# First version of a four-layer conditional residual stack: adapter-sorted token routing, fp16 hi/lo weight and activation splitting, and a hand-synchronised five-engine software pipeline

A Trainium2 kernel in raw Bass, reviewed for correctness before it was run.

## The reference

~~~python
import numpy as np
import jax
import jax.numpy as jnp
def _softmax(x, axis=-1):
    return jax.nn.softmax(x, axis=axis)
def _gelu(x):
    return jax.nn.gelu(x, approximate=True)
def _silu(x):
    return jax.nn.silu(x)
def _sigmoid(x):
    return jax.nn.sigmoid(x)
def _layernorm(x, axis=-1, eps=1e-05):
    m = jnp.mean(x, axis=axis, keepdims=True)
    v = jnp.var(x, axis=axis, keepdims=True)
    return (x - m) / jnp.sqrt(v + eps)
def _scatter_add(tgt, idx, src, axis=0):
    return tgt.at[idx].add(src)
def _segment_sum(src, seg, n):
    return jax.ops.segment_sum(src, seg, n)
kernel_name = 'mk_cond_resid_d4_seqx_r4_d2e8c6'
def setup_inputs(seed: int=0):
    np.random.seed(seed)
    _w = jnp.asarray
    def _rec_inputs():
        import jax
        import jax.numpy as jnp
        _rk = jax.random.key(seed)
        x = -7.109e-05 + 0.9999 * jax.random.normal(jax.random.fold_in(_rk, 1), (64, 64, 1024), jnp.float32)
        _lenS = 64 - jax.random.randint(jax.random.fold_in(_rk, 7), (64,), 0, max(1, 64 // 4) + 1, jnp.int32)
        _lenS2 = 64 - jax.random.randint(jax.random.fold_in(_rk, 8), (64,), 0, max(1, 64 // 4) + 1, jnp.int32)
        itok_B_0_15 = jax.random.randint(jax.random.fold_in(_rk, 11), (64,), 0, 16, jnp.int32)
        itok_B_0_2 = jax.random.randint(jax.random.fold_in(_rk, 12), (64,), 0, 3, jnp.int32)
        itok_B_0_7 = jax.random.randint(jax.random.fold_in(_rk, 13), (64,), 0, 8, jnp.int32)
        return (x, itok_B_0_15, itok_B_0_2, itok_B_0_7)
    x, itok_B_0_15, itok_B_0_2, itok_B_0_7 = _rec_inputs()
    def _L0_cond_setup():
        import jax, jax.numpy as jnp
        import numpy as np
        B, C, T = (64, 64, 1024)
        S, D = (16, 64)
        key = jax.random.key(seed)
        k1, k2, k3 = jax.random.split(key, 3)
        x = jax.random.normal(k1, (B, C, T), dtype=jnp.float32)
        condition = jax.random.randint(k2, (B,), 0, S, dtype=jnp.int64)
        bound = float(np.sqrt(6.0 / C))
        weights = jax.random.uniform(k3, (S, C, D), dtype=jnp.float32, minval=-bound, maxval=bound)
        return {'x': x, 'condition': condition, 'weights': weights}
    _L0_cond_all = _L0_cond_setup()
    _L0_cond_in = {k: v for k, v in _L0_cond_all.items() if k in ('weights',)}
    del _L0_cond_all
    def _L1_cond_setup():
        import jax, jax.numpy as jnp
        import numpy as np
        B, S, D_IN, D_OUT = (4, 512, 1024, 1024)
        R, NUM_LABELERS = (32, 5)
        LORA_SCALING = 16 / 32
        key = jax.random.key(seed)
        k1, k2, k3, k4, k5 = jax.random.split(key, 5)
        x = jax.random.normal(k1, (B, S, D_IN), dtype=jnp.float32)
        labeler_index = jax.random.randint(k2, (B,), 0, NUM_LABELERS, dtype=jnp.int64)
        W = jax.random.normal(k3, (D_OUT, D_IN), dtype=jnp.float32) * 0.02
        lora_A = jax.random.normal(k4, (NUM_LABELERS, D_IN, R), dtype=jnp.float32) * 0.02
        lora_B_w = jax.random.normal(k5, (D_OUT, R), dtype=jnp.float32) * 0.02
        return {'x': x, 'labeler_index': labeler_index, 'W': W, 'lora_A': lora_A, 'lora_B_w': lora_B_w}
    _L1_cond_all = _L1_cond_setup()
    _L1_cond_in = {k: v for k, v in _L1_cond_all.items() if k in ('W', 'lora_A', 'lora_B_w')}
    del _L1_cond_all
    def _L2_cond_setup():
        import jax, jax.numpy as jnp
        import numpy as np
        MAX_LORAS = 16
        IN, OUT = (1024, 1024)
        B, S = (8, 512)
        key = jax.random.key(seed)
        k1, k2, k3 = jax.random.split(key, 3)
        x = jax.random.normal(k1, (B, S, IN), dtype=jnp.float32)
        adapter_ids = jax.random.randint(k2, (B,), 0, MAX_LORAS)
        weight = jax.random.normal(k3, (MAX_LORAS, OUT, IN), dtype=jnp.float32) * 0.02
        return {'x': x, 'adapter_ids': adapter_ids, 'weight': weight}
    _L2_cond_all = _L2_cond_setup()
    _L2_cond_in = {k: v for k, v in _L2_cond_all.items() if k in ('weight',)}
    del _L2_cond_all
    def _L3_cond_setup():
        import jax, jax.numpy as jnp
        import numpy as np
        TOP_K = 2
        LANG_BIAS = 5.0
        SCALING = 32.0 / 16.0
        LANGUAGE_PAD_ID = -1
        key = jax.random.key(seed)
        ks = jax.random.split(key, 6)
        B, T, D, O, E, R = (4, 512, 1024, 1024, 8, 16)
        x = jax.random.normal(ks[0], (B, T, D), dtype=jnp.float32)
        language_ids = jax.random.randint(ks[1], (B,), 0, E).astype(jnp.int64)
        W = jax.random.normal(ks[2], (O, D), dtype=jnp.float32) * (1.0 / np.sqrt(D))
        Wr = jax.random.normal(ks[3], (E, D), dtype=jnp.float32) * (1.0 / np.sqrt(D))
        A = jax.random.normal(ks[4], (E, R, D), dtype=jnp.float32) * (1.0 / np.sqrt(D))
        Bm = jax.random.normal(ks[5], (O, R), dtype=jnp.float32) * 0.0
        Bm = jnp.broadcast_to(Bm, (E, O, R)) + jax.random.normal(ks[5], (E, O, R), dtype=jnp.float32) * 0.02
        return {'x': x, 'language_ids': language_ids, 'W': W, 'Wr': Wr, 'A': A, 'B': Bm}
    _L3_cond_all = _L3_cond_setup()
    _L3_cond_in = {k: v for k, v in _L3_cond_all.items() if k in ('W', 'Wr', 'A', 'B')}
    del _L3_cond_all
    return {'x': x, 'itok_B_0_15': itok_B_0_15, 'itok_B_0_2': itok_B_0_2, 'itok_B_0_7': itok_B_0_7, 'L0_cond_weights': _L0_cond_in['weights'], 'L1_cond_W': _L1_cond_in['W'], 'L1_cond_lora_A': _L1_cond_in['lora_A'], 'L1_cond_lora_B_w': _L1_cond_in['lora_B_w'], 'L2_cond_weight': _L2_cond_in['weight'], 'L3_cond_W': _L3_cond_in['W'], 'L3_cond_Wr': _L3_cond_in['Wr'], 'L3_cond_A': _L3_cond_in['A'], 'L3_cond_B': _L3_cond_in['B']}
def reference(x, itok_B_0_15, itok_B_0_2, itok_B_0_7, L0_cond_weights, L1_cond_W, L1_cond_lora_A, L1_cond_lora_B_w, L2_cond_weight, L3_cond_W, L3_cond_Wr, L3_cond_A, L3_cond_B):
    import jax
    import jax.numpy as jnp
    def _L0_cond_ref(x, condition, weights):
        import jax, jax.numpy as jnp
        import numpy as np
        B, C, T = (64, 64, 1024)
        S, D = (16, 64)
        W = weights[condition]
        return jnp.einsum('bct,bcd->bdt', x, W)
    def _L1_cond_ref(x, labeler_index, W, lora_A, lora_B_w):
        import jax, jax.numpy as jnp
        import numpy as np
        B, S, D_IN, D_OUT = (4, 512, 1024, 1024)
        R, NUM_LABELERS = (32, 5)
        LORA_SCALING = 16 / 32
        base = jnp.einsum('bsi,oi->bso', x, W)
        labelers_A = lora_A[labeler_index]
        low = jnp.einsum('bsi,bir->bsr', x, labelers_A)
        delta = jnp.einsum('bsr,or->bso', low, lora_B_w) * LORA_SCALING
        return base + delta
    def _L2_cond_ref(x, adapter_ids, weight):
        import jax, jax.numpy as jnp
        import numpy as np
        MAX_LORAS = 16
        IN, OUT = (1024, 1024)
        B, S = (8, 512)
        w = weight[adapter_ids]
        return jnp.einsum('bsi,boi->bso', x, w)
    def _L3_cond_ref(x, language_ids, W, Wr, A, B):
        import jax, jax.numpy as jnp
        import numpy as np
        TOP_K = 2
        LANG_BIAS = 5.0
        SCALING = 32.0 / 16.0
        LANGUAGE_PAD_ID = -1
        base = jnp.einsum('btd,od->bto', x, W)
        E = Wr.shape[0]
        logits = jnp.einsum('btd,ed->bte', x.astype(jnp.float32), Wr.astype(jnp.float32))
        expert_targets = language_ids
        valid = expert_targets >= 0
        tgt = jnp.where(valid, expert_targets, 0)
        bias = jax.nn.one_hot(tgt, E, dtype=logits.dtype) * LANG_BIAS
        bias = jnp.where(valid[:, None], bias, 0.0)
        logits = logits + bias[:, None, :]
        topw, topi = jax.lax.top_k(logits, TOP_K)
        weights = jax.nn.softmax(topw, axis=-1)
        gates = jnp.sum(jax.nn.one_hot(topi, E, dtype=weights.dtype) * weights[..., None], axis=-2)
        gates = gates.astype(x.dtype)
        h = jnp.einsum('btd,erd->bter', x, A)
        lora_out = jnp.einsum('bter,bte,eor->bto', h, gates, B)
        return base + SCALING * lora_out
    x = x + _L0_cond_ref(x, itok_B_0_15, L0_cond_weights)
    x = x + _L1_cond_ref(x, itok_B_0_2, L1_cond_W, L1_cond_lora_A, L1_cond_lora_B_w)
    x = x + _L2_cond_ref(x, itok_B_0_15, L2_cond_weight)
    x = x + _L3_cond_ref(x, itok_B_0_7, L3_cond_W, L3_cond_Wr, L3_cond_A, L3_cond_B)
    return x
_drawn_inputs = setup_inputs
def setup_inputs(seed=0):
    import zlib
    import numpy as np
    out = dict(_drawn_inputs(seed))
    spreads = {}
    factors = {}
    for name, (base, spread) in spreads.items():
        noise = np.random.default_rng([zlib.crc32(name.encode()), seed]).standard_normal(out[name].shape)
        drawn = base * np.exp(spread * noise) if base else spread * noise
        out[name] = jnp.asarray(drawn.astype(out[name].dtype))
    for name, factor in factors.items():
        out[name] = (out[name] * factor).astype(out[name].dtype)
    return out
~~~

## The kernel

A first version; none has passed the check yet.

The kernel sorts the 64 batch rows by adapter id on the chip, pairs them into 32 tiles of 128 rows, and runs all four residual layers per tile without returning to DRAM. Large matmuls use fp16 high and low parts in three passes, with power-of-two scales derived from row or tensor maxima. Each layer-2 adapter is loaded and split once, when the sorted order first reaches it, into one of two slots. Explicit semaphores overlap the layer-3 work of one tile with layers 1 and 2 of the next.

~~~python
from contextlib import ExitStack
import concourse.bass as bass
from concourse import mybir
ALU = mybir.AluOpType
ACT = mybir.ActivationFunctionType
F32 = mybir.dt.float32
F16 = mybir.dt.float16
I32 = mybir.dt.int32
U32 = mybir.dt.uint32
X = mybir.AxisListType.X
ABSMAX = bass.bass_isa.ReduceOp.absmax
P = 128
EXPONENT = 0x7F800000
HI, LO = 0, 1
PASSES = [(HI, HI), (HI, LO), (LO, HI)]
TOP = 14
SCALE_MAX = 2.0 ** 60
WCHUNK = 2048
def cond_stack_kernel(nc, x, ids, W0, W1, A1, B1, W2, W3, A3, B3, shape_consts, out):
    B, C, D = x.shape
    NT = B * C // P
    K = D // P
    R1 = B1.shape[0]
    NL = A1.shape[2] // R1
    N1 = A1.shape[2]
    NE = A3.shape[2] - P
    N3 = A3.shape[2]
    RE = P // NE
    WN = K * D
    BANK = 512
    HALVES = D // BANK
    assert 2 * C == P and NT * 2 == B
    with ExitStack() as ctx:
        def sb(name, shape, dt):
            return ctx.enter_context(nc.sbuf_tensor(name, shape, dt))
        def ps(name, shape, dt):
            return ctx.enter_context(nc.psum_tensor(name, shape, dt))
        def sem(name):
            return ctx.enter_context(nc.semaphore(name))
        w1 = sb("w1", [P, 2, WN], F16)
        w3 = sb("w3", [P, 2, WN], F16)
        w2 = sb("w2", [P, 2 * 2 * WN], F16)
        raw = sb("raw", [P, WN], F32)
        a1 = sb("a1", [P, 2, K * N1], F16)
        a3 = sb("a3", [P, 2, K * N3], F16)
        b1 = sb("b1", [R1, D], F32)
        b3 = sb("b3", [P, D], F32)
        w0 = sb("w0", [P, P], F32)
        xs = sb("xs", [P, 4, D], F32)
        xin, x1, x2, x3 = (xs[:, i, :] for i in range(4))
        parts = sb("parts", [P, 2, D], F16)
        xT = [sb(f"x{n}T", [P, 2, K, P], F16) for n in (1, 2, 3)]
        identh = sb("identh", [P, P], F16)
        consts = sb("consts", [P, P + B + 1], F32)
        ident, iotar, iotac = consts[:, 0:P], consts[0:B, P:P + B], consts[0:B, P + B:P + B + 1]
        iotae = consts[:, P:P + NE]
        ones = sb("ones", [1, P], F32)
        rowmax = sb("rowmax", [P, 3], F32)
        expo = sb("expo", [P, 3], F32)
        flip = sb("flip", [P, 3], F32)
        scale = sb("scale", [P, 3], F32)
        unscale = sb("unscale", [P, 3], F32)
        inv3 = sb("inv3", [P, 1], F32)
        NW = 6
        W1_, A1_, W3_, A3_, SLOT = 0, 1, 2, 3, 4
        wmax = sb("wmax", [P, 2], F32)
        wall = sb("wall", [P, 2], F32)
        wexpo = sb("wexpo", [P, 1], F32)
        wflip = sb("wflip", [P, 1], F32)
        wscale = sb("wscale", [P, NW], F32)
        winv = sb("winv", [P, NW], F32)
        winvtop = sb("winvtop", [P, NW], F32)
        c1 = sb("c1", [P, 1], F32)
        c3 = sb("c3", [P, 1], F32)
        w2inv = sb("w2inv", [P, 3], F32)
        lowm = sb("lowm", [P, R1, NL], F32)
        low = sb("low", [P, R1], F32)
        lowT = sb("lowT", [R1, P], F32)
        logits = sb("logits", [P, NE], F32)
        top8 = sb("top8", [P, 8], F32)
        topi = sb("topi", [P, 8], U32)
        topf = sb("topf", [P, 8], F32)
        nmax = sb("nmax", [P, 1], F32)
        g = sb("g", [P, 4], F32)
        gates = sb("gates", [P, 2, NE], F32)
        hg = sb("hg", [P, P], F32)
        hgT = sb("hgT", [P, P], F32)
        vals = sb("vals", [B, 4], F32)
        keycol = sb("keycol", [B, 1], F32)
        pos = sb("pos", [B, 1], F32)
        keyrow = sb("keyrow", [B, B], F32)
        idrow = sb("idrow", [B, B], I32)
        idrowf = sb("idrowf", [B, B], F32)
        idcol = sb("idcol", [B, 3], I32)
        before = sb("before", [B, B], F32)
        perm1h = sb("perm1h", [B, B], F32)
        srt = sb("srt", [1, 4, B], F32)
        new = sb("new", [1, B], F32)
        zrow = sb("zrow", [1, B], F32)
        rank = sb("rank", [1, B], F32)
        parity = sb("parity", [1, B], F32)
        VARIANT, N_1, N_2, R_1, R_2, AD_1, AD_2, SL_1, SL_2, NCTL = range(10)
        ctlf = sb("ctlf", [1, NCTL, NT + 1], F32)
        ctl = sb("ctl", [1, NCTL, NT + 1], I32)
        batch = sb("batch", [1, B], I32)
        tok = sb("tok", [P, 3, NT], F32)
        notslot = sb("notslot", [P, NT], F32)
        lmask = sb("lmask", [P, NT, NL], F32)
        lbias = sb("lbias", [P, NT, NE], F32)
        w0id = sb("w0id", [1, B], I32)
        a1raw = xs[:, 1:4, :].rearrange("p a d -> p (a d)")[:, 0:K * N1]
        a3raw = xs[:, 1:4, :].rearrange("p a d -> p (a d)")[:, K * N1:K * (N1 + N3)]
        w3raw = w2[:, 2 * WN:4 * WN].bitcast(F32)
        psY = ps("psY", [P, D], F32)
        psZ = ps("psZ", [P, D], F32)
        psT = ps("psT", [P, 2, K, P], F16)
        psS = ps("psS", [P, BANK], F32)
        psU = ps("psU", [P, BANK], F32)
        ids_loaded = sem("ids_loaded")
        small_loaded = sem("small_loaded")
        a_loaded = sem("a_loaded")
        w1_loaded = sem("w1_loaded")
        w3_loaded = sem("w3_loaded")
        w2_loaded = sem("w2_loaded")
        x_loaded = sem("x_loaded")
        w0_loaded = sem("w0_loaded")
        stored = sem("stored")
        consts_ready = sem("consts_ready")
        keys_ready = sem("keys_ready")
        sorted_done = sem("sorted_done")
        ctl_ready = sem("ctl_ready")
        tok_done = sem("tok_done")
        route_chain = sem("route_chain")
        wmax_ready = sem("wmax_ready")
        wall_ready = sem("wall_ready")
        wscale_ready = sem("wscale_ready")
        whi_ready = sem("whi_ready")
        wlo_ready = sem("wlo_ready")
        wprep_chain = sem("wprep_chain")
        fixed_hi, fixed_lo = sem("fixed_hi"), sem("fixed_lo")
        tile_whi = sem("tile_whi")
        tile_wlo = sem("tile_wlo")
        l0_done, l1_done, l2_done, l3_done = (sem(f"l{n}_done") for n in range(4))
        la1_done, la3_done = sem("la1_done"), sem("la3_done")
        xT_done = [sem(f"x{n}T_done") for n in (1, 2, 3)]
        lowT_done, hgT_done = sem("lowT_done"), sem("hgT_done")
        x_ready = [sem(f"x{n}_ready") for n in (1, 2, 3)]
        scale_ready = [sem(f"scale{n}_ready") for n in (1, 2, 3)]
        lo_ready = [sem(f"lo{n}_ready") for n in (1, 2, 3)]
        hi_ready = [sem(f"hi{n}_ready") for n in (1, 2, 3)]
        xT_copied = [sem(f"x{n}T_copied") for n in (1, 2, 3)]
        low_masked, low_ready, lowT_copied = sem("low_masked"), sem("low_ready"), sem("lowT_copied")
        top_ready, exp_ready, hg_ready, hgT_copied = (
            sem(n) for n in ("top_ready", "exp_ready", "hg_ready", "hgT_copied"))
        out_ready = sem("out_ready")
        scale_chain = [sem(f"scale{n}_chain") for n in (1, 2, 3)]
        gate_chain = sem("gate_chain")
        FIXED = [(a1raw, K * N1, a1, A1_), (a3raw, K * N3, a3, A3_), (raw, WN, w1, W1_), (w3raw, WN, w3, W3_)]
        NCHUNK = WN // WCHUNK
        FIXED_CHUNKS = sum(-(-n // WCHUNK) for _, n, _, _ in FIXED)
        block = ctx.enter_context(nc.Block())
        @block.sync
        def _(sp):
            def load_x(u, batch_of):
                if not (isinstance(u, int) and u == 0):
                    sp.wait_ge(x_ready[0], u)
                for h in range(2):
                    b = batch_of(h)
                    rows = slice(h * C, h * C + C)
                    sp.dma_start(xin[rows, :], x[bass.ds(b, 1)].rearrange("b c d -> (b c) d")
                                 ).then_inc(x_loaded, 16)
            def load_w0(u, adapter_of):
                for h in range(2):
                    rows = slice(h * C, h * C + C)
                    sp.dma_start(w0[rows, rows], W0[bass.ds(adapter_of(h), 1)].rearrange("a c d -> (a c) d")
                                 ).then_inc(w0_loaded, 16)
            def tile_loads(u):
                load_x(u, lambda h: sp.value_load(batch[0:1, bass.ds(2 * u + h, 1)], min_val=0, max_val=B - 1))
                load_w0(u, lambda h: sp.value_load(w0id[0:1, bass.ds(2 * u + h, 1)], min_val=0, max_val=W2.shape[0] - 1))
            def load_adapter(u, which):
                flag, r, ad = ((N_1, R_1, AD_1), (N_2, R_2, AD_2))[which]
                n = sp.value_load(ctl[0:1, flag, bass.ds(u, 1)], min_val=0, max_val=1)
                prior = sp.value_load(ctl[0:1, r, bass.ds(u, 1)], min_val=0, max_val=W2.shape[0] - 1)
                a = sp.value_load(ctl[0:1, ad, bass.ds(u, 1)], min_val=0, max_val=W2.shape[0] - 1)
                with sp.If(n > 0):
                    sp.wait_ge(whi_ready, prior * NCHUNK)
                    sp.wait_ge(wlo_ready, prior * NCHUNK)
                    sp.dma_start(raw[:, :], W2[bass.ds(a, 1)].rearrange("a p n -> (a p) n")).then_inc(w2_loaded, 16)
            def store(u):
                sp.wait_ge(out_ready, u + 1)
                for h in range(2):
                    b = sp.value_load(batch[0:1, bass.ds(2 * u + h, 1)], min_val=0, max_val=B - 1)
                    sp.dma_start(out[bass.ds(b, 1)].rearrange("b c d -> (b c) d"), x3[h * C:h * C + C, :]
                                 ).then_inc(stored, 16)
            for n in range(3):
                sp.dma_start(idcol[:, n:n + 1], ids[n].rearrange("(b o) -> b o", o=1)).then_inc(ids_loaded, 16)
            sp.dma_start(idrow[:, :], ids[0].partition_broadcast(B)).then_inc(ids_loaded, 16)
            sp.dma_start(consts[:, :], shape_consts).then_inc(ids_loaded, 16)
            sp.dma_start(a1raw, A1.rearrange("p k n -> p (k n)")).then_inc(a_loaded, 16)
            sp.dma_start(a3raw, A3.rearrange("p k n -> p (k n)")).then_inc(a_loaded, 16)
            sp.dma_start(raw[:, :], W1).then_inc(w1_loaded, 16)
            sp.dma_start(w3raw, W3).then_inc(w3_loaded, 16)
            sp.dma_start(b1[:, :], B1).then_inc(small_loaded, 16)
            sp.dma_start(b3[:, :], B3).then_inc(small_loaded, 16)
            sp.wait_ge(ctl_ready, 1)
            sp.wait_ge(consts_ready, 1)
            tile_loads(0)
            sp.wait_ge(fixed_hi, FIXED_CHUNKS)
            sp.wait_ge(fixed_lo, FIXED_CHUNKS)
            load_adapter(0, 0)
            load_adapter(0, 1)
            tile_loads(1)
            load_adapter(1, 0)
            load_adapter(1, 1)
            with sp.Fori(1, NT - 1) as t:
                tile_loads(t + 1)
                load_adapter(t + 1, 0)
                store(t - 1)
                load_adapter(t + 1, 1)
            store(NT - 2)
            store(NT - 1)
            sp.wait_ge(stored, 32 * NT)
        @block.gpsimd
        def _(pool):
            def over_partitions(c):
                pool.wait_ge(wmax_ready, 1)
                pool.wait_ge(wmax_ready, c + 1)
                nc.gpsimd.partition_all_reduce(wall[:, 0:1], wmax[:, 0:1], P, ABSMAX).then_inc(wall_ready, 1)
            for c in range(len(FIXED)):
                over_partitions(c)
            with pool.Fori(0, NT) as t:
                for which in range(2):
                    flag, r = ((N_1, R_1), (N_2, R_2))[which]
                    n = pool.value_load(ctl[0:1, flag, bass.ds(t, 1)], min_val=0, max_val=1)
                    prior = pool.value_load(ctl[0:1, r, bass.ds(t, 1)], min_val=0, max_val=NT)
                    with pool.If(n > 0):
                        over_partitions(prior + len(FIXED))
        @block.scalar
        def _(act):
            def high_parts(src, dst, n, scale_ap, done):
                for c in range(0, n, WCHUNK):
                    m = min(n, c + WCHUNK)
                    nc.scalar.activation(dst(c, m), src[:, c:m], ACT.Copy, scale=scale_ap).then_inc(done, 1)
            def new_adapter(u, which):
                flag, r, sl = ((N_1, R_1, SL_1), (N_2, R_2, SL_2))[which]
                n = act.value_load(ctl[0:1, flag, bass.ds(u, 1)], min_val=0, max_val=1)
                prior = act.value_load(ctl[0:1, r, bass.ds(u, 1)], min_val=0, max_val=NT)
                slot = act.value_load(ctl[0:1, sl, bass.ds(u, 1)], min_val=0, max_val=1)
                with act.If(n > 0):
                    act.wait_ge(wscale_ready, prior + (len(FIXED) + 1))
                    high_parts(raw, lambda c, m: w2[:, bass.ds(slot * (2 * WN) + c, m - c)], WN,
                               wscale[:, bass.ds(slot + SLOT, 1)], whi_ready)
            def new_adapters(u):
                new_adapter(u, 0)
                new_adapter(u, 1)
                act.drain().then_inc(tile_whi, 1)
            def high_part(n, u):
                act.wait_ge(scale_ready[n], u + 1)
                nc.scalar.activation(parts[:, HI, :], (x1, x2, x3)[n], ACT.Copy, scale=scale[:, n:n + 1]
                                     ).then_inc(hi_ready[n], 1)
            def copy_transposed(n, u):
                act.wait_ge(xT_done[n], u + 1)
                nc.scalar.copy(xT[n][:, HI], psT[:, HI])
                nc.scalar.copy(xT[n][:, LO], psT[:, LO]).then_inc(xT_copied[n], 1)
            def copy_lowT(u):
                act.wait_ge(lowT_done, u + 1)
                nc.scalar.copy(lowT[:, :], psU[0:R1, 0:P]).then_inc(lowT_copied, 1)
            def copy_hgT(u):
                act.wait_ge(hgT_done, u + 1)
                nc.scalar.copy(hgT[:, :], psU[:, 0:P]).then_inc(hgT_copied, 1)
            def gate_exp(u):
                act.wait_ge(top_ready, u + 1)
                nc.scalar.activation(g[:, 0:1], top8[:, 1:2], ACT.Exp, bias=nmax[:, 0:1]).then_inc(exp_ready, 1)
            def tile_step(t, first, last):
                if not first:
                    copy_transposed(2, t - 1)
                copy_lowT(t)
                act.wait_ge(*((xT_done[0], 1) if first else (xT_done[2], t)))
                high_part(1, t)
                if not first:
                    gate_exp(t - 1)
                copy_transposed(1, t)
                if not last:
                    high_part(0, t + 1)
                if not first:
                    copy_hgT(t - 1)
                if not last:
                    copy_transposed(0, t + 1)
                high_part(2, t)
                if not last:
                    new_adapters(t + 1)
            for i, (src, n, dst, col) in enumerate(FIXED):
                act.wait_ge(wscale_ready, i + 1)
                high_parts(src, lambda c, m, d=dst: d[:, HI, c:m], n, wscale[:, col:col + 1], fixed_hi)
            act.wait_ge(ctl_ready, 1)
            new_adapters(0)
            high_part(0, 0)
            copy_transposed(0, 0)
            tile_step(0, True, False)
            with act.Fori(1, NT - 1) as t:
                tile_step(t, False, False)
            tile_step(NT - 1, False, True)
            copy_transposed(2, NT - 1)
            gate_exp(NT - 1)
            copy_hgT(NT - 1)
        @block.vector
        def _(dve):
            def scale_from(maxima, e, f, chain, base):
                nc.vector.tensor_scalar(f.bitcast(I32), maxima.bitcast(I32), EXPONENT, EXPONENT,
                                        ALU.bitwise_and, ALU.bitwise_xor).then_inc(chain, 1)
                nc.vector.tensor_scalar(e.bitcast(I32), maxima.bitcast(I32), EXPONENT, None,
                                        ALU.bitwise_and).then_inc(chain, 1)
                dve.wait_ge(chain, base + 2)
            WLINKS = 4
            def weight_scale(c, col, src):
                nc.vector.tensor_reduce(wmax[:, 0:1], src, X, ALU.max, apply_absolute_value=True
                                        ).then_inc(wmax_ready, 1)
                dve.wait_ge(wall_ready, c + 1)
                base = c * WLINKS
                scale_from(wall[:, 0:1], wexpo[:, :], wflip[:, :], wprep_chain, base)
                at = col if isinstance(col, slice) else bass.ds(col, 1)
                nc.vector.tensor_scalar(winv[:, at], wexpo[:, :], 2.0 ** TOP / SCALE_MAX, 2.0 ** -TOP,
                                        ALU.max, ALU.mult).then_inc(wprep_chain, 1)
                nc.vector.tensor_scalar(winvtop[:, at], wexpo[:, :], 2.0 ** TOP / SCALE_MAX, 2.0 ** (-2 * TOP),
                                        ALU.max, ALU.mult).then_inc(wprep_chain, 1)
                nc.vector.tensor_scalar(wscale[:, at], wflip[:, :], 2.0 ** (TOP - 1), SCALE_MAX,
                                        ALU.mult, ALU.min).then_inc(wscale_ready, 1)
            def low_parts(c, src, hi, lo, n, scale_ap, hi_done, hi_base, lo_done):
                dve.wait_ge(wprep_chain, c * WLINKS + WLINKS)
                dve.wait_ge(wscale_ready, c + 1)
                for i, c in enumerate(range(0, n, WCHUNK)):
                    m = min(n, c + WCHUNK)
                    dve.wait_ge(hi_done, hi_base + i + 1)
                    nc.vector.scalar_tensor_tensor(out=lo(c, m), in0=src[:, c:m], scalar=scale_ap, in1=hi(c, m),
                                                   op0=ALU.mult, op1=ALU.subtract).then_inc(lo_done, 1)
            def adapter_event(u, which, body):
                flag, r, sl = ((N_1, R_1, SL_1), (N_2, R_2, SL_2))[which]
                n = dve.value_load(ctl[0:1, flag, bass.ds(u, 1)], min_val=0, max_val=1)
                prior = dve.value_load(ctl[0:1, r, bass.ds(u, 1)], min_val=0, max_val=NT)
                slot = dve.value_load(ctl[0:1, sl, bass.ds(u, 1)], min_val=0, max_val=1)
                with dve.If(n > 0):
                    body(prior, slot)
            def adapter_scale(prior, slot):
                dve.wait_ge(w2_loaded, (prior + 1) * 16)
                weight_scale(prior + len(FIXED), slot + SLOT, raw[:, :])
            def adapter_low(prior, slot):
                low_parts(prior + len(FIXED), raw, lambda c, m: w2[:, bass.ds(slot * (2 * WN) + c, m - c)],
                          lambda c, m: w2[:, bass.ds(slot * (2 * WN) + (WN + c), m - c)], WN,
                          wscale[:, bass.ds(slot + SLOT, 1)], whi_ready, prior * NCHUNK, wlo_ready)
            def adapter_both(prior, slot):
                adapter_scale(prior, slot)
                adapter_low(prior, slot)
            def new_adapters(u):
                adapter_event(u, 0, adapter_low)
                adapter_event(u, 1, adapter_both)
                dve.drain().then_inc(tile_wlo, 1)
            ROWLINKS = (4, 6, 5)
            def split_rows(n, u):
                src = (x1, x2, x3)[n]
                base = u * ROWLINKS[n]
                dve.wait_ge(x_ready[n], u + 1)
                nc.vector.tensor_reduce(rowmax[:, n:n + 1], src, X, ALU.max, apply_absolute_value=True
                                        ).then_inc(scale_chain[n], 1)
                dve.wait_ge(scale_chain[n], base + 1)
                e, f = expo[:, n:n + 1], flip[:, n:n + 1]
                scale_from(rowmax[:, n:n + 1], e, f, scale_chain[n], base + 1)
                nc.vector.tensor_scalar(scale[:, n:n + 1], f, 2.0 ** (TOP - 1), SCALE_MAX,
                                        ALU.mult, ALU.min).then_inc(scale_ready[n], 1)
                if n == 1:
                    nc.vector.tensor_tensor(w2inv[:, 0:1], winvtop[:, SLOT:SLOT + 1], notslot[:, bass.ds(u, 1)],
                                            ALU.mult).then_inc(scale_chain[n], 1)
                    dve.wait_ge(scale_chain[n], base + 4)
                    nc.vector.scalar_tensor_tensor(out=w2inv[:, 1:2], in0=winvtop[:, SLOT + 1:SLOT + 2],
                                                   scalar=tok[:, 2, bass.ds(u, 1)], in1=w2inv[:, 0:1],
                                                   op0=ALU.mult, op1=ALU.add).then_inc(scale_chain[n], 1)
                    dve.wait_ge(scale_chain[n], base + 5)
                by = (winvtop[:, W1_:W1_ + 1], w2inv[:, 1:2], winvtop[:, W3_:W3_ + 1])[n]
                nc.vector.tensor_scalar(unscale[:, n:n + 1], e, 2.0 ** TOP / SCALE_MAX, by,
                                        ALU.max, ALU.mult).then_inc(scale_chain[n], 1)
                if n == 2:
                    nc.vector.tensor_scalar(inv3[:, :], e, 2.0 ** TOP / SCALE_MAX, winvtop[:, A3_:A3_ + 1],
                                            ALU.max, ALU.mult).then_inc(scale_chain[n], 1)
                dve.wait_ge(hi_ready[n], u + 1)
                dve.wait_ge(scale_ready[n], u + 1)
                dve.wait_ge(scale_chain[n], base + ROWLINKS[n])
                nc.vector.scalar_tensor_tensor(out=parts[:, LO, :], in0=src, scalar=scale[:, n:n + 1],
                                               in1=parts[:, HI, :], op0=ALU.mult, op1=ALU.subtract
                                               ).then_inc(lo_ready[n], 1)
            def make_x1(u):
                dve.wait_ge(l0_done, u + 1)
                nc.vector.tensor_tensor(x1, psZ[:, :], xin, ALU.add).then_inc(x_ready[0], 1)
                split_rows(0, u)
            def make_x2(u):
                dve.wait_ge(l1_done, u + 1)
                nc.vector.scalar_tensor_tensor(out=x2, in0=psY[:, :], scalar=unscale[:, 0:1], in1=x1,
                                               op0=ALU.mult, op1=ALU.add).then_inc(x_ready[1], 1)
                split_rows(1, u)
            def make_x3(u, first):
                dve.wait_ge(l2_done, u + 1)
                if not first:
                    dve.wait_ge(stored, u * 32)
                nc.vector.scalar_tensor_tensor(out=x3, in0=psZ[:, :], scalar=unscale[:, 1:2], in1=x2,
                                               op0=ALU.mult, op1=ALU.add).then_inc(x_ready[2], 1)
                split_rows(2, u)
            def make_out(u):
                dve.wait_ge(l3_done, u + 1)
                nc.vector.scalar_tensor_tensor(out=x3, in0=psY[:, :], scalar=unscale[:, 2:3], in1=x3,
                                               op0=ALU.mult, op1=ALU.add).then_inc(out_ready, 1)
            def make_low(u):
                dve.wait_ge(la1_done, u + 1)
                nc.vector.scalar_tensor_tensor(
                    out=lowm[:, :, :], in0=psS[:, 0:N1].rearrange("p (l r) -> p r l", l=NL), scalar=c1[:, 0:1],
                    in1=lmask[:, bass.ds(u, 1), :].to_broadcast([P, R1, NL]),
                    op0=ALU.mult, op1=ALU.mult).then_inc(low_masked, 1)
                dve.wait_ge(low_masked, u + 1)
                nc.vector.tensor_reduce(low[:, :], lowm[:, :, :], X, ALU.add).then_inc(low_ready, 1)
            GLINKS = 10
            def make_gates(u):
                base = u * GLINKS
                dve.wait_ge(la3_done, u + 1)
                nc.vector.scalar_tensor_tensor(out=logits[:, :], in0=psS[:, P:N3], scalar=inv3[:, 0:1],
                                               in1=lbias[:, bass.ds(u, 1), :].rearrange("p u e -> p (u e)"),
                                               op0=ALU.mult, op1=ALU.add).then_inc(gate_chain, 1)
                dve.wait_ge(ids_loaded, 16 * 5)
                dve.wait_ge(gate_chain, base + 1)
                nc.vector.max(top8[:, :], logits[:, :]).then_inc(gate_chain, 1)
                dve.wait_ge(gate_chain, base + 2)
                nc.vector.tensor_scalar(nmax[:, :], top8[:, 0:1], -1.0, None, ALU.mult).then_inc(top_ready, 1)
                nc.vector.max_index(topi[:, :], top8[:, :], logits[:, :]).then_inc(gate_chain, 1)
                dve.wait_ge(gate_chain, base + 3)
                nc.vector.tensor_copy(topf[:, :], topi[:, :]).then_inc(gate_chain, 1)
                dve.wait_ge(exp_ready, u + 1)
                nc.vector.tensor_scalar(g[:, 1:2], g[:, 0:1], 1.0, None, ALU.add).then_inc(gate_chain, 1)
                dve.wait_ge(gate_chain, base + 5)
                nc.vector.reciprocal(g[:, 2:3], g[:, 1:2]).then_inc(gate_chain, 1)
                dve.wait_ge(gate_chain, base + 6)
                nc.vector.tensor_scalar(g[:, 3:4], g[:, 2:3], g[:, 0:1], c3[:, 0:1], ALU.mult, ALU.mult
                                        ).then_inc(gate_chain, 1)
                nc.vector.tensor_scalar(gates[:, 0, :], iotae, topf[:, 0:1], g[:, 2:3], ALU.is_equal, ALU.mult
                                        ).then_inc(gate_chain, 1)
                dve.wait_ge(gate_chain, base + 8)
                nc.vector.tensor_scalar(gates[:, 1, :], iotae, topf[:, 1:2], g[:, 3:4], ALU.is_equal, ALU.mult
                                        ).then_inc(gate_chain, 1)
                dve.wait_ge(gate_chain, base + 9)
                nc.vector.scalar_tensor_tensor(out=gates[:, 0, :], in0=gates[:, 0, :], scalar=c3[:, 0:1],
                                               in1=gates[:, 1, :], op0=ALU.mult, op1=ALU.add
                                               ).then_inc(gate_chain, 1)
                dve.wait_ge(gate_chain, base + 10)
                nc.vector.tensor_tensor(hg[:, :].rearrange("p (e r) -> p e r", e=NE),
                                        psS[:, 0:P].rearrange("p (e r) -> p e r", e=NE),
                                        gates[:, 0, :].unsqueeze(2).to_broadcast([P, NE, RE]),
                                        ALU.mult).then_inc(hg_ready, 1)
            def tile_step(t, first, last):
                make_x2(t)
                if not first:
                    make_gates(t - 1)
                if not last:
                    make_x1(t + 1)
                if not first:
                    make_out(t - 1)
                if not last:
                    adapter_event(t + 1, 0, adapter_scale)
                make_x3(t, first)
                if not last:
                    make_low(t + 1)
                    new_adapters(t + 1)
            links = [0]
            def link(ins):
                ins.then_inc(route_chain, 1)
                links[0] += 1
                dve.wait_ge(route_chain, links[0])
            nc.vector.memset(ones[:, :], 1.0)
            nc.vector.memset(zrow[:, :], 0.0)
            nc.vector.memset(new[:, 0:1], 1.0)
            nc.vector.memset(ctlf[:, :, :], 0.0)
            link(nc.vector.memset(w0[:, :], 0.0))
            dve.wait_ge(ids_loaded, 16 * 5)
            nc.vector.tensor_copy(identh[:, :], ident)
            nc.vector.tensor_copy(vals[:, 0:1], iotac)
            nc.vector.tensor_copy(vals[:, 1:4], idcol[:, :])
            link(nc.vector.tensor_copy(idrowf[:, :], idrow[:, :]))
            nc.vector.scalar_tensor_tensor(out=keyrow[:, :], in0=idrowf[:, :], scalar=float(B), in1=iotar,
                                           op0=ALU.mult, op1=ALU.add)
            link(nc.vector.scalar_tensor_tensor(out=keycol[:, :], in0=vals[:, 1:2], scalar=float(B), in1=iotac,
                                                op0=ALU.mult, op1=ALU.add))
            link(nc.vector.tensor_scalar(before[:, :], keyrow[:, :], keycol[:, 0:1], None, ALU.is_lt))
            link(nc.vector.tensor_reduce(pos[:, :], before[:, :], X, ALU.add))
            nc.vector.tensor_scalar(perm1h[:, :], iotar, pos[:, 0:1], None, ALU.is_equal).then_inc(keys_ready, 1)
            dve.wait_ge(sorted_done, 1)
            link(nc.vector.tensor_copy(srt[:, :, :], psS[0:1, 0:4 * B].rearrange("p (n b) -> p n b", n=4)))
            nc.vector.tensor_copy(batch[:, :], srt[:, 0, :])
            nc.vector.tensor_copy(w0id[:, :], srt[:, 1, :])
            link(nc.vector.tensor_tensor(new[:, 1:B], srt[:, 1, 1:B], srt[:, 1, 0:B - 1], ALU.not_equal))
            nc.vector.tensor_tensor_scan(rank[:, :], new[:, :], zrow[:, :], 0.0, ALU.add, ALU.add)
            nc.vector.tensor_tensor_scan(parity[:, :], new[:, :], zrow[:, :], 1.0, ALU.not_equal, ALU.add
                                         ).then_inc(route_chain, 1)
            links[0] += 1
            dve.wait_ge(route_chain, links[0])
            def pair(row, h):
                return row.rearrange("p (t h) -> p h t", h=2)[:, h, :]
            def ctl_row(n):
                return ctlf[:, n, 0:NT]
            new0, new1 = pair(new[:, :], 0), pair(new[:, :], 1)
            par0, par1 = pair(parity[:, :], 0), pair(parity[:, :], 1)
            ad0, ad1 = pair(srt[:, 1, :], 0), pair(srt[:, 1, :], 1)
            nc.vector.tensor_tensor(ctl_row(N_1), new0, new1, ALU.max)
            nc.vector.tensor_tensor(ctl_row(N_2), new0, new1, ALU.mult)
            nc.vector.tensor_scalar(ctl_row(R_2), pair(rank[:, :], 1), -1.0, None, ALU.add)
            nc.vector.tensor_copy(ctl_row(AD_2), ad1)
            nc.vector.tensor_copy(ctl_row(SL_2), par1)
            nc.vector.scalar_tensor_tensor(out=ctl_row(VARIANT), in0=new1, scalar=2.0, in1=par0,
                                           op0=ALU.mult, op1=ALU.add)
            link(nc.vector.tensor_tensor(ctl_row(AD_1), ad0, ad1, ALU.subtract))
            nc.vector.tensor_tensor(ctl_row(R_1), ctl_row(R_2), ctl_row(N_2), ALU.subtract)
            nc.vector.tensor_tensor(ctl_row(SL_1), ctl_row(SL_2), ctl_row(N_2), ALU.not_equal)
            link(nc.vector.tensor_tensor(ctl_row(AD_1), ctl_row(AD_1), ctl_row(N_2), ALU.mult))
            link(nc.vector.tensor_tensor(ctl_row(AD_1), ctl_row(AD_1), ctl_row(AD_2), ALU.add))
            nc.vector.tensor_copy(ctl[:, :, :], ctlf[:, :, :]).then_inc(ctl_ready, 1)
            dve.wait_ge(tok_done, 1)
            link(nc.vector.tensor_copy(tok[:, :, :], psU[:, 0:3 * NT].rearrange("p (n t) -> p n t", n=3)))
            nc.vector.tensor_scalar(notslot[:, :], tok[:, 2, :], -1.0, 1.0, ALU.mult, ALU.add)
            for n in range(NL):
                nc.vector.tensor_scalar(lmask[:, :, n], tok[:, 0, :], float(n), 0.5, ALU.is_equal, ALU.mult)
            for n in range(NE):
                last = nc.vector.tensor_scalar(lbias[:, :, n], tok[:, 1, :], float(n), 5.0, ALU.is_equal, ALU.mult)
            link(last)
            loaded = [(a_loaded, 32), (a_loaded, 32), (w1_loaded, 16), (w3_loaded, 16)]
            done = 0
            for i, (src, n, dst, col) in enumerate(FIXED):
                dve.wait_ge(*loaded[i])
                weight_scale(i, slice(col, col + 1), src[:, 0:n])
                low_parts(i, src, lambda c, m, d=dst: d[:, HI, c:m], lambda c, m, d=dst: d[:, LO, c:m], n,
                          wscale[:, col:col + 1], fixed_hi, done, fixed_lo)
                done += -(-n // WCHUNK)
            link(nc.vector.tensor_tensor(c1[:, :], wscale[:, W1_:W1_ + 1], winv[:, A1_:A1_ + 1], ALU.mult))
            link(nc.vector.tensor_scalar(c3[:, :], wscale[:, W3_:W3_ + 1], winv[:, A3_:A3_ + 1], 2.0,
                                         ALU.mult, ALU.mult))
            dve.wait_ge(fixed_lo, FIXED_CHUNKS)
            adapter_event(0, 0, adapter_scale)
            new_adapters(0)
            make_x1(0)
            make_low(0)
            tile_step(0, True, False)
            with dve.Fori(1, NT - 1) as t:
                tile_step(t, False, False)
            tile_step(NT - 1, False, True)
            make_gates(NT - 1)
            make_out(NT - 1)
        @block.tensor
        def _(pe):
            def layer0(u, tiles_before):
                pe.wait_ge(x_loaded, (u + 1) * 32)
                pe.wait_ge(w0_loaded, (u + 1) * 32)
                if tiles_before == 1:
                    pe.wait_ge(x_ready[0], 1)
                elif tiles_before == 2:
                    pe.wait_ge(x_ready[2], u - 1)
                for n in range(HALVES):
                    cols = slice(n * BANK, n * BANK + BANK)
                    last = nc.tensor.matmul(psZ[:, cols], w0[:, :], xin[:, cols], start=True, stop=True)
                last.then_inc(l0_done, 1)
            def transposes(n, u, free):
                pe.wait_ge(hi_ready[n], u + 1)
                pe.wait_ge(lo_ready[n], u + 1)
                if free is not None:
                    pe.wait_ge(*free)
                for part in (HI, LO):
                    for k in range(K):
                        last = nc.tensor.transpose(psT[:, part, k, :], parts[:, part, k * P:k * P + P], identh[:, :])
                last.then_inc(xT_done[n], 1)
            def projection(xt, w, n, done):
                for k in range(K):
                    for i, (xp, wp) in enumerate(PASSES):
                        last = nc.tensor.matmul(psS[:, 0:n], xt[:, xp, k, :], w[:, wp, k * n:k * n + n],
                                                start=(k == 0 and i == 0), stop=(k == K - 1 and i == 2))
                last.then_inc(done, 1)
            def product(xt, w, n, more):
                for k in range(K):
                    for i, (xp, wp) in enumerate(PASSES):
                        nc.tensor.matmul(psY[:, n * BANK:n * BANK + BANK], xt[:, xp, k, :],
                                         w[:, wp, k * D + n * BANK:k * D + n * BANK + BANK],
                                         start=(k == 0 and i == 0), stop=False)
            def low_rank(lhsT, rows, b, done):
                for n in range(HALVES):
                    last = nc.tensor.matmul(psY[:, n * BANK:n * BANK + BANK], lhsT, b[0:rows, n * BANK:n * BANK + BANK],
                                            start=False, stop=True)
                last.then_inc(done, 1)
            def layer1(t, x3_before, tiles_before):
                pe.wait_ge(xT_copied[0], t + 1)
                if tiles_before == 2:
                    pe.wait_ge(hg_ready, t - 1)
                projection(xT[0], a1, N1, la1_done)
                if tiles_before == 2:
                    pe.wait_ge(out_ready, t - 1)
                product(xT[0], w1, 0, True)
                if tiles_before:
                    transposes(2, t - 1, (xT_copied[0], t + 1))
                product(xT[0], w1, 1, True)
                pe.wait_ge(low_ready, t + 1)
                if tiles_before == 2:
                    pe.wait_ge(hgT_copied, t - 1)
                nc.tensor.transpose(psU[0:R1, 0:P], low[:, :], ident).then_inc(lowT_done, 1)
                pe.wait_ge(lowT_copied, t + 1)
                low_rank(lowT[:, :], R1, b1, l1_done)
            def layer3(v, x1_next, x2_next):
                pe.wait_ge(xT_copied[2], v + 1)
                if x2_next:
                    pe.wait_ge(low_ready, v + 2)
                projection(xT[2], a3, N3, la3_done)
                if x1_next:
                    layer0(v + 2, 2)
                if x2_next:
                    pe.wait_ge(x_ready[1], v + 2)
                product(xT[2], w3, 0, True)
                if x2_next:
                    transposes(1, v + 1, (xT_copied[2], v + 1))
                product(xT[2], w3, 1, True)
                pe.wait_ge(hg_ready, v + 1)
                if x2_next:
                    pe.wait_ge(lowT_copied, v + 2)
                nc.tensor.transpose(psU[:, 0:P], hg[:, :], ident).then_inc(hgT_done, 1)
                pe.wait_ge(hgT_copied, v + 1)
                low_rank(hgT[:, :], P, b3, l3_done)
            def layer2_half(variant, n):
                def weights(slot, part, k):
                    at = (slot * 2 + part) * WN + k * D + n * BANK
                    return w2[:, at:at + BANK]
                for v in range(4):
                    with pe.If(variant == v):
                        for k in range(K):
                            for i, (xp, wp) in enumerate(PASSES):
                                start, stop = k == 0 and i == 0, k == K - 1 and i == 2
                                cols = slice(n * BANK, n * BANK + BANK)
                                if v < 2:
                                    last = nc.tensor.matmul(psZ[:, cols], xT[1][:, xp, k, :], weights(v, wp, k),
                                                            start=start, stop=stop)
                                else:
                                    for h, slot in enumerate((v - 2, 3 - v)):
                                        rows = slice(h * C, h * C + C)
                                        last = nc.tensor.matmul(psZ[rows, cols], xT[1][:, xp, k, rows],
                                                                weights(slot, wp, k), start=start, stop=stop)
                        if n == HALVES - 1:
                            last.then_inc(l2_done, 1)
            def layer2(t, x1_next):
                pe.wait_ge(xT_copied[1], t + 1)
                pe.wait_ge(tile_whi, t + 1)
                pe.wait_ge(tile_wlo, t + 1)
                if x1_next:
                    pe.wait_ge(x_ready[0], t + 2)
                variant = pe.value_load(ctl[0:1, VARIANT, bass.ds(t, 1)], min_val=0, max_val=3)
                layer2_half(variant, 0)
                if x1_next:
                    transposes(0, t + 1, (xT_copied[1], t + 1))
                layer2_half(variant, 1)
            pe.wait_ge(keys_ready, 1)
            for n in range(4):
                last = nc.tensor.matmul(psS[0:1, n * B:n * B + B], vals[:, n:n + 1], perm1h[:, :], start=True, stop=True)
            last.then_inc(sorted_done, 1)
            pe.wait_ge(ctl_ready, 1)
            for n, row in enumerate((srt[:, 2, :], srt[:, 3, :], parity[:, :])):
                for h in range(2):
                    last = nc.tensor.matmul(psU[h * C:h * C + C, n * NT:n * NT + NT], ones[:, 0:C],
                                            row.rearrange("p (t h) -> p h t", h=2)[:, h, :], start=True, stop=True)
            last.then_inc(tok_done, 1)
            layer0(0, 0)
            transposes(0, 0, None)
            pe.wait_ge(fixed_hi, FIXED_CHUNKS)
            pe.wait_ge(fixed_lo, FIXED_CHUNKS)
            pe.wait_ge(small_loaded, 32)
            layer1(0, None, 0)
            layer0(1, 1)
            transposes(1, 0, (xT_copied[0], 1))
            layer2(0, True)
            layer1(1, True, 1)
            layer3(0, True, True)
            layer2(1, True)
            with pe.Fori(2, NT - 1) as t:
                layer1(t, True, 2)
                layer3(t - 1, True, True)
                layer2(t, True)
            layer1(NT - 1, True, 2)
            layer3(NT - 2, False, True)
            layer2(NT - 1, False)
            transposes(2, NT - 1, (xT_copied[1], NT))
            layer3(NT - 1, False, False)
def kernel(**inputs):
    import concourse.bacc as _bacc
    import numpy as _np
    from concourse import mybir as _mybir
    from concourse.bass_utils import run_bass_kernel_spmd as _run
    x = _np.ascontiguousarray(inputs["x"])
    b, c, d = x.shape
    k = d // 128
    def by_contraction(w):
        return _np.ascontiguousarray(w.reshape(w.shape[0], k, 128).transpose(2, 1, 0))
    def flat(w):
        return w.reshape(128, -1)
    nl, _, r1 = inputs["L1_cond_lora_A"].shape
    ne, r3, _ = inputs["L3_cond_A"].shape
    w2 = inputs["L2_cond_weight"]
    na = w2.shape[0]
    a1 = _np.ascontiguousarray(inputs["L1_cond_lora_A"].reshape(nl, k, 128, r1).transpose(2, 1, 0, 3)).reshape(128, k, nl * r1)
    a3 = by_contraction(_np.concatenate([inputs["L3_cond_A"].reshape(ne * r3, d), inputs["L3_cond_Wr"]], 0))
    consts = _np.zeros((128, 128 + b + 1), _np.float32)
    consts[:, 0:128] = _np.eye(128, dtype=_np.float32)
    consts[:, 128:128 + b] = _np.arange(b, dtype=_np.float32)
    consts[:, 128 + b] = _np.arange(128, dtype=_np.float32)
    arrays = {
        "x": x,
        "itok_adapter": _np.ascontiguousarray(inputs["itok_B_0_15"]),
        "itok_label": _np.ascontiguousarray(inputs["itok_B_0_2"]),
        "itok_language": _np.ascontiguousarray(inputs["itok_B_0_7"]),
        "W0": _np.ascontiguousarray(inputs["L0_cond_weights"]),
        "W1": flat(by_contraction(inputs["L1_cond_W"])),
        "A1": a1,
        "B1": _np.ascontiguousarray(inputs["L1_cond_lora_B_w"].T),
        "W2": _np.ascontiguousarray(w2.reshape(na, d, k, 128).transpose(0, 3, 2, 1)).reshape(na, 128, k * d),
        "W3": flat(by_contraction(inputs["L3_cond_W"])),
        "A3": a3,
        "B3": _np.ascontiguousarray(inputs["L3_cond_B"].transpose(0, 2, 1)).reshape(ne * r3, d),
        "consts": consts,
    }
    nc = _bacc.Bacc("TRN2", target_bir_lowering=False, num_devices=1, dynamic_dma_scratch_size=1024)
    ap = {n: nc.dram_tensor(f"in_{n}", a.shape, _mybir.dt.from_np(a.dtype), kind="ExternalInput").ap()
          for n, a in arrays.items()}
    out = nc.dram_tensor("out", x.shape, _mybir.dt.float32, kind="ExternalOutput").ap()
    cond_stack_kernel(nc, ap["x"], [ap["itok_adapter"], ap["itok_label"], ap["itok_language"]], ap["W0"], ap["W1"],
                      ap["A1"], ap["B1"], ap["W2"], ap["W3"], ap["A3"], ap["B3"], ap["consts"], out)
    r = _run(nc, [{f"in_{n}": a for n, a in arrays.items()}], core_ids=[0])
    return r.results[0]["out"]
~~~

## The check

The check is the build for the chip, then a run in the instruction-level simulator with its race detector on. The run must end, and the outputs must be finite and agree with the reference within bounds. The ways it can end:

A. it passes
B. a data race: two accesses to the same memory (SBUF, PSUM or DRAM) that nothing orders, a PSUM bank conflict among them
C. a semaphore race: a wait that different increments can meet, or an increment or clear that is not ordered with a wait and can change what the wait sees
D. deadlock or hang: instructions wait on each other for ever, whether the build finds the cycle, the simulator stops, or the run times out
E. NaN or inf turns up in an output or on the way
F. wrong values: finite, but they differ from the reference by more than the check allows
G. a read of memory that was never written or still holds another tile's data, or an access out of bounds
H. the build refuses the kernel: no space, an operand or instruction that the hardware rules do not allow, or a check of the builder such as low-precision accumulation
I. the chip stops the program with an error

## The review, before the run

**Space.** The large SBUF tensors are `w1`, `w3`, `w2`, `raw`, `xs` and the three `xT` tensors. With everything else rounded up to 32 bytes, the total is about 228,000 bytes per partition. That leaves roughly 352 bytes under 224 KiB minus the 1,024-byte scratch, so it fits, but barely. PSUM is 2+2+2+1+1 = 8 banks, which is exactly full.

**Routing prologue.** `ids_loaded` receives five DMAs, and DVE waits for `16 * 5`. `keys_ready` orders `vals` and `perm1h` before the PE sort. `sorted_done` orders `psS` before the copy to `srt`. `ctl_ready` and `tok_done` order the `psU` broadcast. The parity scan starts at 1.0 with `not_equal`, so the first adapter gets slot 0 and each new one toggles. `R_1`, `R_2`, `AD_1` and `SL_1` work out for one or two new adapters per tile. `ctlf` is cleared first, so its spare column is defined.

**Fixed weights.** `a1raw` and `a3raw` occupy 2,368 of the 3,072 floats in x1..x3. `w3raw` aliases slot 1 of `w2`. All are consumed before reuse, because SP waits for `fixed_hi` and `fixed_lo` at 1+1+4+4 = 10 chunks. `wmax` and `wall` are single-buffered. DVE rewrites `wmax` only after `wall_ready`, and Pool rewrites `wall` only after the next `wmax_ready`, which follows DVE's chained read. `wprep_chain` advances 4 per weight, matching `WLINKS`.

**DMA counts.** `x_loaded` and `w0_loaded` gain 32 per tile, and PE waits for `(u + 1) * 32`. The next `load_x` is held by `x_ready[0]`, so increments of two tiles do not mix. `stored` also gains 32 per tile.

**Chain counts.** `ROWLINKS` (4, 6, 5) matches the increments in `split_rows`. `GLINKS = 10` matches `make_gates`.

**SP's gate before the first tile (least trusted).** After issuing the initial loads, the sync program executes:

`sp.wait_ge(ctl_ready, 1)`
`sp.wait_ge(consts_ready, 1)`
`tile_loads(0)`

`ctl_ready` is raised by DVE's copy into `ctl`. For `consts_ready`, each engine was searched for a matching increment:

- DVE's memsets end in `link(nc.vector.memset(w0[:, :], 0.0))`, and `link` increments only `route_chain`.
- The `identh`, `vals` and `idrowf` copies increment nothing, or only `route_chain`.
- `perm1h` raises `keys_ready`.
- ACT raises `fixed_hi`, `whi_ready`, `tile_whi`, `exp_ready`, and the hi and copy semaphores.
- Pool raises only `wall_ready`.
- PE raises done semaphores only.
- No DMA carries it.

The name appears exactly twice, at its creation and at this wait. Its value stays 0, so SP never passes the gate.

The consequences follow directly:

- PE finishes the sort and token broadcasts, enters `layer0(0, 0)`, and stops at `pe.wait_ge(x_loaded, (u + 1) * 32)`, needing 32 with 0 delivered.
- DVE completes the four fixed weights, enters `adapter_event(0, 0, adapter_scale)` with `N_1` = 1 for tile 0, and stops at `dve.wait_ge(w2_loaded, (prior + 1) * 16)`.
- ACT stops at `wscale_ready` 5, and Pool stops at `wmax_ready` 5.
- No engine holds an instruction that could release SP.

The ordering this wait seems meant to give is the `w0` clear before the block-diagonal loads. That is already implied by `ctl_ready`, because DVE links on the `w0` memset long before raising it. The wait is therefore redundant for correctness and fatal for progress.

**Could something else fail earlier?** Everything that runs before the stall is ordered by the links and semaphores above. No unwritten memory is read there, and no two engines share a PSUM bank without a semaphore. The remaining earlier risk is a build refusal over the roughly 352-byte SBUF margin or an operand form.

Chances: A 1, B 3, C 2, D 86, E 1, F 1, G 1, H 5, I 0.

Forecast: D.

## The result

The version deadlocked.

~~~text
DeadlockException: Deadlock detected!
simulate(): machine quiescent with 7 timeline(s) still parked — deadlock:
  core 0 I-1448: parked on SemWait { wait: SyncWait { sync_type: semaphore, id: 105, ant_name: Some("w2_loaded"), wait_mode: sem_ge_reg, wait_value: None, wait_reg: Some("DVE_tmp_1445") }, receive_overhead_ns: 7 }
  core 0 I-1450: parked on DeviceAcquire { device: Engine { engine: DVE, component: WAIT_STAGE }, role: OTHER, parts: DeviceParts { mask: 65535, mode: 0 } }
  core 0 I-2702: parked on SemWait { wait: SyncWait { sync_type: semaphore, id: 106, ant_name: Some("x_loaded"), wait_mode: sem_ge_imm, wait_value: Some(32), wait_reg: None }, receive_overhead_ns: 12 }
  core 0 I-5037: parked on SemWait { wait: SyncWait { sync_type: semaphore, id: 117, ant_name: Some("wscale_ready"), wait_mode: sem_ge_reg, wait_value: None, wait_reg: Some("Activation_tmp_785") }, receive_overhead_ns: 4 }
  core 0 I-66: parked on SemWait { wait: SyncWait { sync_type: semaphore, id: 109, ant_name: Some("consts_ready"), wait_mode: sem_ge_imm, wait_value: Some(1), wait_reg: None }, receive_overhead_ns: 0 }
  core 0 I-695: parked on SemWait { wait: SyncWait { sync_type: semaphore, id: 115, ant_name: Some("wmax_ready"), wait_mode: sem_ge_reg, wait_value: None, wait_reg: Some("Pool_tmp_692") }, receive_overhead_ns: 35 }
  core 0 I-696: parked on DeviceAcquire { device: Engine { engine: Pool, component: WAIT_STAGE }, role: OTHER, parts: DeviceParts { mask: 65535, mode: 0 } }
  The program has branches, so an instruction said to be still to come may never run.
  Core 0: SP is stuck at I-66 (TensorLoad, kernel.py:178): consts_ready (Sem109) is 0 and must be >= 1. Nothing found on this core adds to it.
  Core 0: PE is stuck at I-2702 (EventSemaphore, just before kernel.py:560): x_loaded (Sem106) is 0 and must be >= 32. SP I-78 (DMACopy, kernel.py:170) would add 16, but comes 4 instructions after I-66, where SP is stuck; 5 more instructions would add to it.
  Core 0: DVE is stuck at I-1448 (TensorReduce, kernel.py:316): w2_loaded (Sem105) is 0 and must be >= 16. SP I-160 (DMACopy, kernel.py:188) would add 16, but comes 34 instructions after I-66, where SP is stuck; 5 more instructions would add to it.
  Core 0: PL is stuck at I-695 (PartitionAllReduce, kernel.py:228): wmax_ready (Sem115) is 4 and must be >= 5. DVE I-1448 (TensorReduce, kernel.py:316) would add 1, but DVE is stuck at it; 5 more instructions would add to it.
[cut]
~~~

## The repair

A later version passed the same check. Against the failing version:

~~~diff
--- before.py
+++ after.py
@@ -64,7 +64,8 @@
         NW = 6
         W1_, A1_, W3_, A3_, SLOT = 0, 1, 2, 3, 4
         wmax = sb("wmax", [P, 2], F32)
-        wall = sb("wall", [P, 2], F32)
+        wall = sb("wall", [P, 1], F32)
+        onecol = sb("onecol", [P, 1], F32)
         wexpo = sb("wexpo", [P, 1], F32)
         wflip = sb("wflip", [P, 1], F32)
         wscale = sb("wscale", [P, NW], F32)
@@ -125,7 +126,6 @@
         x_loaded = sem("x_loaded")
         w0_loaded = sem("w0_loaded")
         stored = sem("stored")
-        consts_ready = sem("consts_ready")
         keys_ready = sem("keys_ready")
         sorted_done = sem("sorted_done")
         ctl_ready = sem("ctl_ready")
@@ -203,7 +203,6 @@
             sp.dma_start(b1[:, :], B1).then_inc(small_loaded, 16)
             sp.dma_start(b3[:, :], B3).then_inc(small_loaded, 16)
             sp.wait_ge(ctl_ready, 1)
-            sp.wait_ge(consts_ready, 1)
             tile_loads(0)
             sp.wait_ge(fixed_hi, FIXED_CHUNKS)
             sp.wait_ge(fixed_lo, FIXED_CHUNKS)
@@ -223,9 +222,12 @@
         @block.gpsimd
         def _(pool):
             def over_partitions(c):
-                pool.wait_ge(wmax_ready, 1)
                 pool.wait_ge(wmax_ready, c + 1)
-                nc.gpsimd.partition_all_reduce(wall[:, 0:1], wmax[:, 0:1], P, ABSMAX).then_inc(wall_ready, 1)
+                nc.gpsimd.tensor_tensor(wmax[:, 1:2], wmax[:, 0:1], onecol[:, :], ALU.mult)
+                pool.drain()
+                nc.gpsimd.partition_all_reduce(wall[:, 0:1], wmax[:, 1:2], P, ABSMAX).then_inc(wall_ready, 1)
+            nc.gpsimd.memset(onecol[:, :], 1.0)
+            pool.drain()
             for c in range(len(FIXED)):
                 over_partitions(c)
             with pool.Fori(0, NT) as t:
@@ -421,8 +423,7 @@
                 nc.vector.scalar_tensor_tensor(out=logits[:, :], in0=psS[:, P:N3], scalar=inv3[:, 0:1],
                                                in1=lbias[:, bass.ds(u, 1), :].rearrange("p u e -> p (u e)"),
                                                op0=ALU.mult, op1=ALU.add).then_inc(gate_chain, 1)
-                dve.wait_ge(ids_loaded, 16 * 5)
-                dve.wait_ge(gate_chain, base + 1)
+                dve.drain()
                 nc.vector.max(top8[:, :], logits[:, :]).then_inc(gate_chain, 1)
                 dve.wait_ge(gate_chain, base + 2)
                 nc.vector.tensor_scalar(nmax[:, :], top8[:, 0:1], -1.0, None, ALU.mult).then_inc(top_ready, 1)
@@ -470,6 +471,7 @@
                 links[0] += 1
                 dve.wait_ge(route_chain, links[0])
             nc.vector.memset(ones[:, :], 1.0)
+            nc.vector.memset(winvtop[:, :], 1.0)
             nc.vector.memset(zrow[:, :], 0.0)
             nc.vector.memset(new[:, 0:1], 1.0)
             nc.vector.memset(ctlf[:, :, :], 0.0)
~~~

## Which parts matter

Each of these was run through the same check:

- the repair without its part at lines 128 to 128 (from `consts_ready = sem("consts_ready")`) of the failing version: passed the check
- the repair without its part at lines 226 to 228 (from `pool.wait_ge(wmax_ready, 1)`) of the failing version: passed the check
- the repair without its part at lines 424 to 425 (from `dve.wait_ge(ids_loaded, 16 * 5)`) of the failing version: passed the check
- only the part of the repair at lines 206 to 206 (from `sp.wait_ge(consts_ready, 1)`) of the failing version: read memory that it had not written, or went out of bounds ("RuntimeError: Attempt to read data for sbuf tensor winvtop (id: 35) accessed memory that's uninitialized")
- the repair without its part at lines 473 to 473 (from `nc.vector.memset(zrow[:, :], 0.0)`) of the failing version: read memory that it had not written, or went out of bounds ("RuntimeError: Attempt to read data for sbuf tensor winvtop (id: 36) accessed memory that's uninitialized")
- only the part of the repair at lines 67 to 67 (from `wall = sb("wall", [P, 2], F32)`) of the failing version: deadlocked, as before

## Why

**The fault.** SP executes `sp.wait_ge(consts_ready, 1)` and nothing in the kernel increments that semaphore. The name occurs only at `consts_ready = sem("consts_ready")` and at this wait. The tool agrees: "consts_ready (Sem109) is 0 and must be >= 1. Nothing found on this core adds to it."

**Order on SP.** The initial loads are issued first, then `sp.wait_ge(ctl_ready, 1)` passes. The `consts_ready` wait comes next. The tool attaches it to I-66, a TensorLoad, which fits the first `value_load` inside `tile_loads(0)`. Every later DMA of SP lies behind it: the x load I-78 comes 4 instructions after I-66, and the adapter load I-160 comes 34 after.

**The other engines.**

- PE passes the sort and the token broadcast and reaches `layer0(0, 0)`. There `pe.wait_ge(x_loaded, (u + 1) * 32)` needs 32 and finds 0. The increments are SP's, behind I-66.
- DVE finishes the four entries of `FIXED` and enters `adapter_event(0, 0, adapter_scale)`. It waits for `w2_loaded` >= 16 on the reduce I-1448. That increment is I-160, also behind I-66.
- Pool waits for `wmax_ready` >= 5 with 4 counted, because the fifth increment belongs to DVE's stuck I-1448.
- ACT waits on `wscale_ready`; by the code it needs a fifth increment, which DVE gives only after that reduce.

There is no cycle of waits. One wait has no producer, and the other four engines queue behind it. The remaining two of the seven parked timelines, I-1450 and I-696, are waiting for the DVE and Pool wait stages.

**What removes it.** Deleting the wait in the SP program is the cure. With that change alone, the run no longer deadlocks and fails later on an uninitialised read of `winvtop`. The deletion loses no ordering for the `w0` clear: DVE links on the memset of `w0` well before it raises `ctl_ready`, and SP still waits for `ctl_ready`.

**A second fault, hidden by the first.** `split_rows(1, u)` reads both slot columns of `winvtop` and blends them by the 0/1 parity in `tok`. If the two rows of tile 0 share an adapter, only slot 0 has a scale when `make_x2(0)` runs. The next adapter's scale comes later in `tile_step`. The message names the tensor, not the column; by the code, slot 1 is the column that can still be unwritten.

The added `nc.vector.memset(winvtop[:, :], 1.0)` removes this. It is a cure rather than a silencer, since an unused slot's 1.0 is multiplied by an exact 0. The repair without that memset fails with the same kind of read.

**What has nothing to do with it.**

- The `consts_ready` declaration, the changed body of `over_partitions`, and the drain in `make_gates` can each be left out and the check still passes.
- The change to `wall` and `onecol` applied alone still deadlocks.

**Not settled.** The wait deletion plus the `winvtop` memset, with nothing else, is the smallest repair the runs point to, but that pair was not run. The repair without the `wall` part was also not shown.

## On a chip

As written, the same wait would leave SP stuck on a chip, since no instruction raises the semaphore; the Trainium skill's "Debugging Trainium Hangs" lists unsatisfiable semaphore waits among the usual causes of a kernel hang. This rests on that page and the code, and no chip run is shown. The hidden read of `winvtop` could also do harm there, because stale bytes that decode as NaN or inf give NaN when multiplied by zero; this is reasoned from the code and floating-point rules, and was not run.

## The review in hindsight

The forecast was right, and the deciding step was the search for a producer: "The name appears exactly twice, at its creation and at this wait." The review then named the semaphores at which PE, DVE, ACT and Pool stop correctly. The tool confirms `wmax_ready` 5; its printed lines name `wscale_ready` for ACT but hold the value in a register, so the 5 there rests on the code. Its statement that the wait was redundant for ordering is supported by the repair, which deletes it.

There is one real gap, which did not affect the letter. The review checked `split_rows` only for counts: "`ROWLINKS` (4, 6, 5) matches the increments in `split_rows`." It did not ask whether each operand there had been written. The lines `in0=winvtop[:, SLOT + 1:SLOT + 2]` and `adapter_event(t + 1, 0, adapter_scale)`, the latter placed after `make_x2(t)` in `tile_step`, show that slot 1's scale can be read before any adapter fills it. Its remark that no unwritten memory is read was limited to the code before the stall, and there the run does not contradict it.

## What to carry to other kernels

In hand-synchronised kernels, list every semaphore and find at least one increment for each wait; a wait for more than the semaphore's starting value, with no producer, stops its engine and then whatever depends on that engine's later work. After finding a deadlock, keep reading past it, because code behind the stall has not been exercised: here removing the wait alone exposed an uninitialised read. When a value is selected by multiplying with a 0/1 mask, every candidate must hold a finite value before the first selection, including slots not yet filled.
